# A change to a kernel

A Trainium2 kernel in Tile. Each change is traced through the code before it is run; then its result is given, and at the end why.

## The inputs

The reference program's inputs, by name, type and shape:

~~~text
x: float32 [4096, 512]
adj: float32 [4096, 4096]
L0_gnn_Wq: float32 [512, 512]
L0_gnn_bq: float32 [512]
L0_gnn_Wk: float32 [512, 512]
L0_gnn_bk: float32 [512]
L0_gnn_Wv: float32 [512, 512]
L0_gnn_bv: float32 [512]
L1_gnn_W1: float32 [512, 128]
L1_gnn_b1: float32 [128]
L1_gnn_W2: float32 [128, 512]
L1_gnn_b2: float32 [512]
~~~

## The kernel

This version passes the check below.

~~~python
import math
from collections import defaultdict
from contextlib import ExitStack
import concourse.bass as bass
import concourse.tile as tile
from concourse import mybir
from concourse.bass import ts
from concourse.masks import make_identity
from concourse._compat import with_exitstack
F32 = mybir.dt.float32
AF = mybir.ActivationFunctionType
ALU = mybir.AluOpType
AX = mybir.AxisListType
PSUM = bass.MemoryType.PSUM
DRAM = bass.MemoryType.DRAM
P = 128
W = 512
CW = 1024
@with_exitstack
def tile_graph_attention_then_gcn(
    ctx: ExitStack,
    tc: tile.TileContext,
    x: bass.AP,
    xT: bass.AP,
    adj: bass.AP,
    adjT: bass.AP,
    wqT: bass.AP,
    wkT: bass.AP,
    wvT: bass.AP,
    bq: bass.AP,
    bk: bass.AP,
    bv: bass.AP,
    w1: bass.AP,
    b1: bass.AP,
    w2: bass.AP,
    b2: bass.AP,
    out: bass.AP,
):
    nc = tc.nc
    N, D = x.shape
    H = w1.shape[1]
    NT = N // P
    ND = D // P
    NG = N // W
    NP = NT // 2
    HW = W // 2
    NCK = N // CW
    PER = W // P
    HALF_SCALE = 0.5 / math.sqrt(D)
    EPS = 1e-5
    ctx.enter_context(tc.manual_schedule())
    const = ctx.enter_context(tc.tile_pool(name="const", bufs=1))
    dram = ctx.enter_context(tc.tile_pool(name="dram", bufs=1, space=DRAM))
    psum = ctx.enter_context(tc.tile_pool(name="psum", bufs=2, space=PSUM))
    ident = const.tile([P, P], F32, name="ident")
    ones = const.tile([P, P], F32, name="ones")
    half_t = const.tile([P, 1], F32, name="half_t")
    bq_t = const.tile([P, ND], F32, name="bq_t")
    bk_t = const.tile([P, ND], F32, name="bk_t")
    b1_t = const.tile([P, 2], F32, name="b1_t")
    t_sb = const.tile([P, NT, H], F32, name="t_sb")
    c_sb = const.tile([P, NT], F32, name="c_sb")
    c0_t = const.tile([P, 1], F32, name="c0_t")
    ub_t = const.tile([P, ND], F32, name="ub_t")
    u_d = [dram.tile([P, 7, 2, HW], F32, name=f"u_d{g}") for g in range(NG)]
    s_d = {
        (k, d): dram.tile([P, 2, 2, P], F32, name=f"s_d{k}_{d}")
        for k in range(4)
        for d in range(NG)
    }
    BLOCKS = ((0, 2), (2, 4), (4, 8), (8, 12), (12, 16))
    xs_d = {a: dram.tile([P, 4, b - a, 2 * P], F32, name=f"xs_d{a}") for a, b in BLOCKS}
    x1_d = [dram.tile([P, 2, D], F32, name=f"x1_d{i}") for i in range(NT // 2)]
    utp = ctx.enter_context(tc.tile_pool(name="utp", bufs=8, side="right"))
    att = ctx.enter_context(ExitStack())
    sap = att.enter_context(tc.tile_pool(name="sap", bufs=8, side="right"))
    accp = att.enter_context(tc.tile_pool(name="accp", bufs=1, side="right"))
    bcp = att.enter_context(tc.tile_pool(name="bcp", bufs=1, side="right"))
    small = att.enter_context(tc.tile_pool(name="small", bufs=4, side="right"))
    xnp = att.enter_context(tc.tile_pool(name="xnp", bufs=3, side="right"))
    form = ExitStack()
    mp = form.enter_context(tc.tile_pool(name="mp", bufs=1, side="right"))
    m_t = mp.tile([P, ND, D], F32, name="m_t")
    g_t = mp.tile([P, D], F32, name="g_t")
    xtp = form.enter_context(tc.tile_pool(name="xtp", bufs=2, side="right"))
    uop = form.enter_context(tc.tile_pool(name="uop", bufs=1, side="right"))
    def bank(tag, name, bufs=1):
        return psum.tile([P, W], F32, tag=tag, name=name, bufs=bufs)
    m_tags = ["m0", "m1"]
    def mbank(name):
        m_tags.append(m_tags.pop(0))
        return bank(m_tags[-1], name)
    S1, S2, S3, S4, A11, A12, A22 = range(7)
    B11, B21, B22, T1, T2, T3, T4 = range(7)
    B12 = T4
    OPERANDS = {1: (A11, B11), 2: (A12, B21), 3: (S4, B22), 4: (A22, T4), 5: (S1, T1),
                6: (S2, T2), 7: (S3, T3)}
    ORDER = (1, 2, 6, 7, 5, 4, 3)
    UT, UO, XTS, SA, S, XN, CB, MB, MACC, LACC, O, OT, RL, XR, T = ({} for _ in range(15))
    def load_xts(b):
        XTS[b] = xtp.tile([P, ND, W], F32, tag="xt", name=f"xt{b}")
        nc.sync.dma_start(XTS[b], xT[:, ts(b, W)].rearrange("(c p) i -> p c i", p=P))
    def u_products(b):
        ps = {}
        def one(o, c):
            def go():
                if c == 0:
                    ps[o] = bank("o", f"psu{b}_{o}", 4)
                nc.tensor.matmul(
                    ps[o], m_t[:, c, ts(o, P)], XTS[b][:, c, :], start=c == 0, stop=c == ND - 1
                )
                if c == ND - 1:
                    if o == 0:
                        if b:
                            UO[b] = uop.tile([P, 7, 2, HW], F32, tag="ut", name=f"uo{b}")
                        else:
                            for k in ORDER:
                                new_operand(0, k)
                    pair = (B11, B12) if o < 2 else (B21, B22)
                    if b:
                        to = UO[b][:, pair[0] : pair[1] + 1 : pair[1] - pair[0], o % 2, :]
                        todo = [(to, ps[o].rearrange("p (h i) -> p h i", h=2))]
                    else:
                        todo = [
                            (UT[0, pair[h]][:, o % 2, :], ps[o][:, ts(h, HW)]) for h in range(2)
                        ]
                    for to, src in todo:
                        nc.scalar.activation(
                            to, src, AF.Identity, bias=ub_t[:, o : o + 1], scale=HALF_SCALE
                        )
                    if o == ND - 1:
                        if b:
                            combine_u(nc.gpsimd, {k: UO[b][:, k] for k in range(7)})
                            nc.gpsimd.dma_start(u_d[b], UO[b])
                        else:
                            combine_u(nc.vector, {k: UT[0, k] for k in range(7)})
            return go
        return [one(o, c) for o in range(ND) for c in range(ND)]
    def combine_u(eng, ut):
        for out_, a, b_ in ((T1, B12, B11), (T2, B22, T1), (T3, B22, B12), (T4, B21, T2)):
            eng.tensor_tensor(ut[out_], ut[a], ut[b_], ALU.subtract)
    def new_operand(g, k):
        b = OPERANDS[k][1]
        UT[g, b] = utp.tile([P, 2, HW], F32, tag="ut", name=f"ut{g}_{b}")
        return b
    def load_operand(g, k):
        b = new_operand(g, k)
        nc.sync.dma_start(UT[g, b], u_d[g][:, b])
    PLAIN = {A11: (0, 0), A12: (2, 0), A22: (2, 1)}
    def plain(d, a):
        c, t = PLAIN[a]
        return XTS[d].rearrange("p c (t a j) -> p c t a j", t=2, j=P)[:, c : c + 2, t]
    def form_s(d):
        a11, a12, a22 = (plain(d, a) for a in (A11, A12, A22))
        a21 = XTS[d].rearrange("p c (t a j) -> p c t a j", t=2, j=P)[:, 0:2, 1]
        for a in (A11, A12, A22):
            SA[0, d, a] = plain(d, a)
        for a in (S1, S2, S3, S4):
            SA[0, d, a] = sap.tile([P, 2, 2, P], F32, tag="sa", name=f"sa0_{d}_{a}")
        s1, s2, s3, s4 = (SA[0, d, a] for a in (S1, S2, S3, S4))
        tt = nc.vector.tensor_tensor
        return [
            lambda: tt(s1, a21, a22, ALU.add),
            lambda: tt(s2, s1, a11, ALU.subtract),
            lambda: tt(s3, a11, a21, ALU.subtract),
            lambda: tt(s4, a12, s2, ALU.subtract),
        ]
    def store_s(d):
        for a in (S1, S2, S3, S4):
            nc.sync.dma_start(s_d[a, d], SA[0, d, a])
    def load_s(g, d, k):
        a = OPERANDS[k][0]
        SA[g, d, a] = sap.tile([P, 2, 2, P], F32, tag="sa", name=f"sa{g}_{d}_{a}")
        if a in PLAIN:
            c, t = PLAIN[a]
            src = xT[c * P : (c + 2) * P, d * W + t * 2 * P : d * W + (t + 1) * 2 * P]
            nc.sync.dma_start(
                SA[g, d, a].rearrange("p c a j -> p c (a j)"),
                src.rearrange("(c p) i -> p c i", p=P),
            )
        else:
            nc.sync.dma_start(SA[g, d, a], s_d[a, d])
    def sum_x(q):
        w = t_sb[:, ts(q % 3, 8), :].rearrange("p (a b) c -> p a (b c)", a=4)
        a11, a21, a12, a22 = (w[:, k] for k in range(4))
        nc.sync.dma_start(
            w.rearrange("p (t a) c -> p t (a c)", t=2),
            x[ts(q // 2, W), :].rearrange("(t j p) d -> j p t d", p=P, t=2)[q % 2],
        )
        def row_part(r):
            if q >= PER // 2:
                row_parts(q // 2 * PER + q % 2 + 2 * r, w[:, 2 * r : 2 * r + 2].rearrange("p a d -> p (a d)"))
        def add():
            tt = nc.gpsimd.tensor_tensor
            tt(a22, a21, a22, ALU.add)
            tt(a21, a21, a11, ALU.subtract)
            tt(a11, a22, a11, ALU.subtract)
            tt(a12, a12, a11, ALU.subtract)
        def store():
            a = max(a for a, _ in BLOCKS if a <= q)
            nc.gpsimd.dma_start(xs_d[a][:, :, q - a, :], w)
        T["sum_x", q] = row_part, add, store
    def begin_scores(g, d):
        S[g, d] = adjp.tile([P, 2, 2, W], F32, tag="adj", name=f"s{g}_{d}")
        s = S[g, d].rearrange("p t j i -> p (t j) i")
        nc.scalar.copy(s, CB[g].unsqueeze(1).to_broadcast([P, 4, W]))
    def add_scores(g, d):
        s = S[g, d].rearrange("p t j i -> p (t j) i")
        nc.gpsimd.dma_start(
            s,
            adjT[ts(d, 4 * P), ts(g, W)].rearrange("(t p) i -> p t i", p=P),
            accum_op=ALU.add,
        )
    def pair(g, q):
        return S[g, q // 2][:, :, q % 2]
    def spread(col, name):
        dg = sap.tile([P, PER, P], F32, tag="sa", name=f"diag{name}")
        nc.vector.tensor_tensor(
            dg,
            ident.unsqueeze(1).to_broadcast([P, PER, P]),
            col.unsqueeze(2).to_broadcast([P, PER, P]),
            ALU.mult,
        )
        T["diag", name] = dg
    def in_every_row(name, into):
        dg = T.pop(("diag", name))
        ps = mbank(f"bc{name}")
        nc.tensor.matmul(ps, ones, dg.rearrange("p r i -> p (r i)"), start=True, stop=True)
        nc.scalar.copy(into, ps)
    def load_rows(g):
        XR[g] = rowp.tile([P, PER, D], F32, tag="xr", name=f"xr{g}")
        nc.sync.dma_start(XR[g], x[ts(g, W), :].rearrange("(r p) d -> p r d", p=P))
    def row_parts(i, xr):
        product = t_sb[:, 24 : 24 + PER, :].rearrange("p a b -> p (a b)")
        nc.vector.scalar_tensor_tensor(
            product, xr, 1.0, g_t, ALU.mult, ALU.mult, accum_out=c_sb[:, i : i + 1]
        )
    def add_c0(g):
        c = c_sb[:, ts(g, PER)]
        nc.vector.tensor_scalar(c, c, c0_t, None, ALU.add)
        spread(c, f"c{g}")
    def row_consts(g):
        CB[g] = bcp.tile([P, W], F32, tag="cb", name=f"cb{g}")
        in_every_row(f"c{g}", CB[g])
    def qk(g, d, k, j):
        if k == 1 and j == 0:
            T["X"] = bank("x", f"X{g}_{d}")
        if k in (2, 7) and j == 0:
            T["Y"] = bank("y", f"Y{g}_{d}_{k}")
        a, b = OPERANDS[k]
        for c in range(2):
            nc.tensor.matmul(
                T["X" if k in (1, 6, 5, 3) else "Y"][:, ts(j, HW)],
                SA[g, d, a][:, c, j, :],
                UT[g, b][:, c, :],
                start=k in (1, 2, 7) and j == 0 and c == 0,
                stop=c == 1,
                skip_group_check=True,
            )
    def qk_read(g, d, k):
        ps = T["X" if k in (1, 6, 5, 3) else "Y"].rearrange("p (j i) -> p j i", j=2)
        h, i = {1: (0, 0), 2: (0, 0), 6: (1, 0), 7: (1, 1), 5: (1, 1), 4: (1, 0), 3: (0, 1)}[k]
        ck = S[g, d][:, h, :, ts(i, HW)]
        nc.vector.tensor_tensor(ck, ps, ck, ALU.add)
    def new_max(g, q, h):
        ck = pair(g, q)
        if q == 0:
            if h == 0:
                MACC[g] = accp.tile([P, W], F32, tag="macc", name=f"macc{g}")
                nc.vector.tensor_tensor(MACC[g], ck[:, 0, :], ck[:, 1, :], ALU.max)
        else:
            nc.vector.tensor_tensor(MACC[g], MACC[g], ck[:, h, :], ALU.max)
    def turn(acc, name):
        ps = mbank(name)
        for r in range(PER):
            nc.tensor.transpose(ps[:, ts(r, P)], acc[:, ts(r, P)], ident)
        return ps.rearrange("p (r j) -> p r j", j=P)
    def turn_max(g):
        ps = turn(MACC[g], f"mt{g}")
        m = small.tile([P, PER], F32, tag="m", name=f"m{g}")
        nc.vector.tensor_reduce(m, ps, AX.X, ALU.max)
        spread(m, f"m{g}")
    def spread_max(g):
        MB[g] = bcp.tile([P, W], F32, tag="mb", name=f"mb{g}")
        in_every_row(f"m{g}", MB[g])
    def shift(g, q, h):
        ck = pair(g, q)[:, h, :]
        nc.vector.tensor_tensor(ck, ck, MB[g], ALU.subtract)
    def exps(g, q):
        ck = pair(g, q)
        nc.scalar.activation(ck, ck, AF.Exp, scale=2.0)
    def sums(g, q):
        ck = pair(g, q)
        if q == 0:
            LACC[g] = accp.tile([P, W], F32, tag="lacc", name=f"lacc{g}")
            nc.gpsimd.tensor_tensor(LACC[g], ck[:, 0, :], ck[:, 1, :], ALU.add)
        else:
            for h in range(2):
                nc.gpsimd.tensor_tensor(LACC[g], LACC[g], ck[:, h, :], ALU.add)
    PHASES = [(g, a, b, k) for g in range(NG) for a, b in BLOCKS for k in ORDER]
    def load_x(n):
        g, a, b, k = PHASES[n]
        pool = xnp2 if n % 4 == 3 else xnp
        XN[n] = pool.tile([P, b - a, 2 * P], F32, tag="xn", name=f"xn{n}")
        plain = {1: (0, 0), 2: (1, 0), 4: (1, 1)}
        if k in plain:
            t, f = plain[k]
            src = x.rearrange("(d t j p) f -> t p d j f", p=P, t=2, j=2)[t]
            for d in range(a // 2, b // 2):
                nc.sync.dma_start(
                    XN[n][:, 2 * d - a : 2 * d - a + 2], src[:, d, :, ts(f, 2 * P)]
                )
        else:
            nc.sync.dma_start(XN[n], xs_d[a][:, {6: 0, 7: 1, 3: 2, 5: 3}[k]])
    def quarters(g, q):
        ck = pair(g, q)
        return ck[:, 0, :HW], ck[:, 0, HW:], ck[:, 1, :HW], ck[:, 1, HW:]
    def px_t2(g, q):
        b11, b12, _, b22 = quarters(g, q)
        nc.gpsimd.tensor_tensor(b12, b12, b11, ALU.subtract)
        nc.gpsimd.tensor_tensor(b12, b22, b12, ALU.subtract)
    def px_t34(g, q):
        b = pair(g, q)[:, :, :HW]
        t2 = pair(g, q)[:, 0, HW:].unsqueeze(1).to_broadcast([P, 2, HW])
        nc.vector.tensor_tensor(b, b, t2, ALU.subtract)
    def px_t1(g, q):
        _, t2, _, b22 = quarters(g, q)
        nc.vector.tensor_tensor(t2, b22, t2, ALU.subtract)
    px_reads = []
    def px_read(g, first, k):
        letter = "PX" if k in (1, 6, 5, 3) else "PY"
        ps = T[letter].rearrange("p (f i) -> p f i", f=2)
        f, i = {1: (0, 0), 2: (0, 0), 6: (1, 0), 7: (1, 1), 5: (1, 1), 4: (1, 0), 3: (0, 1)}[k]
        to = OT[g][:, 2 * f : 2 * f + 2, ts(i, HW)]
        def go():
            if first and k in (1, 6, 7, 3):
                nc.scalar.copy(to, ps)
            else:
                nc.vector.tensor_tensor(to, ps, to, ALU.add)
        px_reads.append((letter, go))
    def read_px(letters=("PX", "PY")):
        for one in list(px_reads):
            if one[0] in letters:
                px_reads.remove(one)
                one[1]()
    PX_US = 0.43
    def px_items(g):
        def one(n, q, f):
            _, a, b, k = PHASES[n]
            def go():
                if q == a and f == 0:
                    if n + 3 < len(PHASES):
                        load_x(n + 3)
                    if k in (6, 5, 3, 4):
                        read_px(("PY",) if k == 4 else ("PX",))
                    if k == 1 and a == 0:
                        OT[g] = rowp.tile([P, ND, W], F32, tag="ot", name=f"ot{g}")
                    if k in (1, 2, 7):
                        T["PX" if k == 1 else "PY"] = bank("o", f"p{n}", 4)
                begins = k in (1, 2, 7) and q == a
                nc.tensor.matmul(
                    T["PX" if k in (1, 6, 5, 3) else "PY"][:, ts(f, HW)],
                    XN[n][:, q - a, ts(f, P)],
                    quarters(g, q)[{1: 0, 2: 2, 6: 1, 7: 0, 5: 1, 4: 2, 3: 3}[k]],
                    start=begins and f == 0,
                    stop=q == b - 1,
                    skip_group_check=True,
                )
                if f == 1:
                    if k == 6:
                        px_t34(g, q)
                    if k == 7:
                        px_t1(g, q)
                    if q == b - 1:
                        px_read(g, a == 0, k)
            return PX_US, go
        return [
            one(n, q, f)
            for n, (g_, a, b, k) in enumerate(PHASES)
            if g_ == g
            for q in range(a, b)
            for f in range(2)
        ]
    def row_sums(g):
        ps = turn(LACC[g], f"l{g}")
        l = small.tile([P, PER], F32, tag="l", name=f"l{g}")
        nc.vector.tensor_reduce(l, ps, AX.X, ALU.add)
        RL[g] = small.tile([P, PER], F32, tag="rl", name=f"rl{g}")
        nc.vector.reciprocal(RL[g], l)
    def add_bv(g):
        xr = XR[g]
        for r in range(PER):
            nc.gpsimd.tensor_tensor(xr[:, r, :], xr[:, r, :], bv_t, ALU.add)
    def norm_stats(pool, r):
        stats = pool.tile([P, nc.vector.BN_STATS_DIM], F32, tag="stats", name="stats")
        nc.vector.bn_stats(stats, r)
        mv = pool.tile([P, nc.vector.BN_AGGR_DIM], F32, tag="mv", name="mv")
        nc.vector.bn_aggr(mv, stats)
        rstd = pool.tile([P, 1], F32, tag="rstd", name="rstd")
        nc.gpsimd.tensor_scalar(rstd, mv[:, 1:2], EPS, None, ALU.add)
        nc.gpsimd.tensor_tensor(rstd, rstd, half_t, ALU.pow)
        shift = pool.tile([P, 1], F32, tag="shift", name="shift")
        nc.gpsimd.tensor_scalar(shift, mv[:, 0:1], rstd, -1.0, ALU.mult, ALU.mult)
        return shift, rstd
    def norm_apply(r, shift, rstd):
        nc.scalar.activation(r, r, AF.Identity, bias=shift, scale=rstd)
    def layer_norm(pool, r):
        norm_apply(r, *norm_stats(pool, r))
    def rows_out(g, r, c):
        if c == 0 and r == 0:
            read_px()
        if c == 0:
            T["ro"] = mbank(f"x1_{g}_{r}")
        ps = T["ro"]
        nc.tensor.matmul(
            ps, OT[g][:, c, ts(r, P)], wv_t[:, c, :], start=c == 0, stop=c == ND - 1
        )
        if c == ND - 1:
            xr = XR[g][:, r, :]
            nc.vector.scalar_tensor_tensor(xr, ps, RL[g][:, r : r + 1], xr, ALU.mult, ALU.add)
            T["norm", g, r] = norm_stats(small, xr)
    def rows_norm(g, r):
        norm_apply(XR[g][:, r, :], *T.pop(("norm", g, r)))
    def add_b2(g, r):
        xb = sap.tile([P, D], F32, tag="sa", name=f"xb{g}_{r}")
        nc.gpsimd.tensor_tensor(xb, XR[g][:, r, :], b2_t, ALU.add)
        i = g * PER + r
        nc.gpsimd.dma_start(x1_d[i // 2][:, i % 2], xb)
    def project(g, r):
        ps = mbank(f"x1ps{g}_{r}")
        for c in range(ND):
            nc.tensor.transpose(ps[:, ts(c, P)], XR[g][:, r, ts(c, P)], ident)
        x1t = rowp.tile([P, ND, P], F32, tag="x1t", name=f"x1t{g}_{r}")
        nc.scalar.copy(x1t.rearrange("p c i -> p (c i)"), ps)
        T["x1t", g, r] = x1t
    def project2(g, r):
        x1t = T.pop(("x1t", g, r))
        ps = mbank(f"tps{g}_{r}")
        for c in range(ND):
            nc.tensor.matmul(
                ps[:, :H], x1t[:, c, :], w1_t[:, c, :], start=c == 0, stop=c == ND - 1
            )
        nc.vector.tensor_copy(t_sb[:, g * PER + r, :], ps[:, :H])
    def row_items(g, between):
        def item(us, f, *args):
            return us, lambda: f(*args)
        def out(r):
            return [item(0.86, rows_out, g, r, c) for c in range(ND)]
        def norm(r):
            return [item(0, rows_norm, g, r), item(0, add_b2, g, r)]
        def pro(r):
            return [item(0.44, project, g, r)]
        def pro2(r):
            return [item(0.9, project2, g, r)]
        w = between
        return [
            *out(0), *out(1), *norm(0), *out(2), *norm(1), *out(3), *norm(2), *w(2), *pro(0),
            *norm(3), *w(2), *pro(1), *w(2), *pro2(0), *w(2), *pro(2), *w(2), *pro2(1), *w(2),
            *pro(3), *w(2), *pro2(2), *w(4), *pro2(3),
        ]
    with tc.tile_pool(name="wqk", bufs=1) as wp:
        wk_t = wp.tile([P, ND, D], F32, name="wk_t")
        wq_t = wp.tile([P, ND, D], F32, name="wq_t")
        wk_n = wp.tile([P, ND, D], F32, name="wk_n")
        wq_n = wp.tile([P, ND, D], F32, name="wq_n")
        bq_r = wp.tile([P, W], F32, name="bq_r")
        bk_r = wp.tile([P, W], F32, name="bk_r")
        g_c = wp.tile([P, ND], F32, name="g_c")
        nc.scalar.dma_start(bk_t, bk)
        nc.scalar.dma_start(bq_t, bq)
        for w_t, wT in ((wq_t, wqT), (wk_t, wkT)):
            for o in range(2):
                nc.sync.dma_start(
                    w_t[:, :, ts(o, D // 2)],
                    wT.rearrange("(c p) o -> p c o", p=P)[:, :, ts(o, D // 2)],
                )
        make_identity(nc, ident)
        nc.gpsimd.memset(ones, 1.0)
        nc.gpsimd.memset(half_t, -0.5)
        load_xts(0)
        rows0 = t_sb[:, : PER * PER, :].rearrange("p (r a) b -> p r (a b)", r=PER)
        nc.sync.dma_start(rows0, x[:W, :].rearrange("(r p) d -> p r d", p=P))
        load_xts(1)
        for i in range(4):
            nc.gpsimd.dma_start(
                b1_t[ts(i // 2, H // 2), i % 2 : i % 2 + 1], b1[ts(i % 2, H // 2), :]
            )
        def evict(n, out_, in_):
            if n % 2:
                nc.vector.tensor_copy(out_, in_)
            else:
                nc.scalar.copy(out_, in_)
        def times(w_t, b_r, into):
            product = t_sb[:, 24 : 24 + PER, :].rearrange("p a b -> p (a b)")
            for c in range(into.shape[1]):
                nc.vector.scalar_tensor_tensor(
                    product,
                    w_t[:, c, :],
                    HALF_SCALE,
                    b_r,
                    ALU.mult,
                    ALU.mult,
                    accum_out=into[:, c : c + 1],
                )
        for name, b_t, b_r in (("bk", bk_t, bk_r), ("bq", bq_t, bq_r)):
            spread(b_t, name)
            in_every_row(name, b_r)
        for w_t, w_n in ((wq_t, wq_n), (wk_t, wk_n)):
            for o in range(ND):
                ps = bank("o", f"psw{o}", 4)
                for c in range(ND):
                    nc.tensor.transpose(ps[:, ts(c, P)], w_t[:, c, ts(o, P)], ident)
                evict(o, w_n[:, o, :], ps)
        times(wq_t, bk_r, g_c)
        spread(g_c, "g")
        times(wk_t, bq_r, ub_t)
        for a in range(ND):
            ps = bank("o", f"psm{a}", 4)
            for o in range(ND):
                nc.tensor.matmul(
                    ps, wq_n[:, o, ts(a, P)], wk_n[:, o, :], start=o == 0, stop=o == ND - 1
                )
            evict(a, m_t[:, a, :], ps)
            if a == 1:
                in_every_row("g", g_t)
                times(bq_r.unsqueeze(1), bk_r, c0_t)
                for r in range(PER):
                    row_parts(r, rows0[:, r, :])
                add_c0(0)
    SLOTS = 12
    adjp = ctx.enter_context(tc.tile_pool(name="adjp", bufs=SLOTS))
    first = u_products(0)
    for f in first[:ND]:
        f()
    row_consts(0)
    begin_scores(0, 0)
    add_scores(0, 0)
    for f in form_s(0):
        f()
    for f in first[ND:]:
        f()
    hooks = defaultdict(list)
    def at(unit, n, f, *args):
        n += unit * len(ORDER)
        hooks[n // len(ORDER), n % len(ORDER)].append(lambda: f(*args))
    def run(unit, n):
        for f in hooks.pop((unit, n), ()):
            f()
    work = {}
    work[0] = 11, [(0.86, f) for g in range(1, 6) for f in u_products(g)]
    work[11] = 7, [(0.86, f) for g in range(6, NG) for f in u_products(g)]
    for g in range(2, NG):
        at(max((g - 1) * ND * ND // 7 - 1, 0), 0, load_xts, g)
    formed = {}
    for d in range(NG):
        if d:
            at(2 * d - 2, 4, lambda d: formed.update({d: form_s(d)}), d)
            for n in range(4):
                at(2 * d - 2, 4 + 3 * n, lambda d, n: formed[d][n](), d, n)
        at(2 * d, 1, store_s, d)
    for q in range(NP):
        at(max(q - 1, 0), 0, sum_x, q)
        for r in range(2):
            at(q, 3 + 2 * r, lambda q, r: T["sum_x", q][0](r), q, r)
        at(q, 6, lambda q: T["sum_x", q][1](), q)
        at(q + 1, 2, lambda q: T["sum_x", q][2](), q)
    HH = H // 2
    ST = {}
    def left(src, a, q):
        t, h = {A11: (0, 0), A12: (1, 0), A22: (1, 1)}[a]
        return src[:, 2 * q + t, ts(h, HH)]
    def sums_of(src, into, half, qa, qb):
        if qa == half:
            for a in (S1, S2, S3, S4):
                into[a, half] = utp.tile([P, 2, HW], F32, tag="ut", name=f"st{len(into)}")
        v = src.rearrange("p (q t) (g h) -> p t g q h", t=2, g=2)[:, :, :, qa:qb]
        a11, a21, a12, a22 = (v[:, t, h] for t in range(2) for h in range(2))
        s1, s2, s3, s4 = (
            into[a, half].rearrange("p c (q h) -> p (c q) h", h=HH)[:, qa - half : qb - half]
            for a in (S1, S2, S3, S4)
        )
        tt = nc.gpsimd.tensor_tensor
        tt(s1, a21, a22, ALU.add)
        tt(s2, s1, a11, ALU.subtract)
        tt(s3, a11, a21, ALU.subtract)
        tt(s4, a12, s2, ALU.subtract)
    def sum_t(half, qa, qb):
        sums_of(t_sb, ST, half, qa, qb)
    ORDER1 = (1, 2, 6, 5, 7, 4, 3)
    BANKS = {1: "x", 2: "y", 6: "o", 5: "o", 7: "o", 4: "o", 3: "m0"}
    loads = []
    UNITS = []
    parts = []
    blocks = [(0, 0, 512), (0, 2048, 512), (1, 0, 512), (1, 2048, 256)]
    for n, (_, i0, w) in enumerate(blocks):
        pairs = 512 // w
        for q in range(0, NP, pairs):
            UNITS.append((n, q, pairs))
            for s in range(2):
                if pairs == 1:
                    loads.append((2 * q * P, 2, i0 + s * 2 * w, 2 * w))
                else:
                    loads.append((2 * (q + s) * P, 2, i0, 4 * w))
    i0 = 2048 + 1024
    for cols in (W, W // 2, W // 2):
        parts.append((i0, cols, len(loads)))
        per = 2048 // cols
        loads += [(j * P, per, i0, cols) for j in range(0, NT, per)]
        i0 += cols
    assert i0 == N
    CK, TT, BK = {}, {}, {}
    def load_to(u):
        while len(CK) < min(2 * u + 2, len(loads)):
            j, tiles, i, cols = loads[len(CK)]
            ck = adjp.tile([P, tiles, cols], F32, tag="adj", name=f"ck{len(CK)}")
            nc.sync.dma_start(
                ck, adjT[j : j + tiles * P, i : i + cols].rearrange("(t p) i -> p t i", p=P)
            )
            CK[len(CK)] = ck
    def right(u, i, half, b):
        pairs = UNITS[u][2]
        w = 512 // pairs
        m, s = (2 * u + half, 0) if pairs == 1 else (2 * u + i, half)
        if b in (T1, T3, T2):
            return TT[m][:, (T1, T3, T2).index(b), ts(s, w)]
        t, h = {B11: (0, 0), T4: (0, 1), B21: (1, 0), B22: (1, 1)}[b]
        return CK[m].rearrange("p t (s h w) -> p t s h w", h=2, w=w)[:, t, s, h]
    def b_side(u):
        def views(m):
            w = 512 // UNITS[u][2]
            v = CK[m].rearrange("p t (s h w) -> p t h s w", h=2, w=w)
            return v, TT[m].rearrange("p k (s w) -> p k s w", w=w)
        def t13(m):
            TT[m] = adjp.tile([P, 3, W], F32, tag="adj", name=f"tt{m}")
            v, t = views(m)
            nc.vector.tensor_tensor(t[:, :2], v[:, :, 1], v[:, 0], ALU.subtract)
        def t2(m):
            v, t = views(m)
            nc.vector.tensor_tensor(t[:, 2], v[:, 1, 1], t[:, 0], ALU.subtract)
        def t4(m):
            v, t = views(m)
            nc.vector.tensor_tensor(v[:, 0, 1], v[:, 1, 0], t[:, 2], ALU.subtract)
        return [lambda f=f, m=m: f(m) for f in (t13, t2, t4) for m in (2 * u, 2 * u + 1)]
    def open_block(n):
        w = blocks[n][2]
        BK[n] = {
            k: bank(BANKS[k], f"b{n}_{k}", 4 if BANKS[k] == "o" else 1)[:, :w] for k in (1, 2)
        }
    def product(u, k):
        n, q0, pairs = UNITS[u]
        if k not in BK[n]:
            w = blocks[n][2]
            BK[n][k] = bank(BANKS[k], f"b{n}_{k}", 4 if BANKS[k] == "o" else 1)[:, :w]
        src, sums = (h_sb, SH) if blocks[n][0] else (t_sb, ST)
        a, b = OPERANDS[k]
        for i in range(pairs):
            q = q0 + i
            if a in (A11, A12, A22):
                lhs = left(src, a, q)
            else:
                lhs = sums[a, q // 8 * 8].rearrange("p c (q h) -> p (c q) h", h=HH)[:, q % 8]
            for half in range(2):
                nc.tensor.matmul(
                    BK[n][k][ts(half, HH)],
                    lhs,
                    right(u, i, half, b),
                    start=q == 0,
                    stop=q == NP - 1,
                )
    def strassen(n, beside, done=()):
        w = blocks[n][2]
        mine = [u for u, (b, _, _) in enumerate(UNITS) if b == n]
        if n not in BK:
            open_block(n)
        def post(k):
            add = lambda to, a: nc.vector.tensor_tensor(to, BK[n][k], a, ALU.add)
            if k == 1:
                C[n] = [
                    pools[1].tile([P, 2 * w], F32, tag=c, name=f"{c}{n}", padded_shape=[P, 2 * W])
                    for c in ("cl", "ch")
                ]
            c11, c12, c21, c22 = (c[:, ts(i, w)] for c in C[n] for i in range(2))
            if k == 1:
                nc.scalar.copy(c21, BK[n][k])
            elif k == 2:
                add(c11, c21)
            elif k == 6:
                add(c21, c21)
            elif k == 5:
                add(c12, c21)
            elif k == 7:
                add(c22, c12)
                add(c21, c21)
            elif k == 4:
                add(c21, c21)
            else:
                add(c12, c12)
        for u in mine:
            load_to(u + 2)
            ahead = b_side(u + 1) if u + 1 < len(UNITS) else []
            for s, k in enumerate(ORDER1):
                if s < len(ahead):
                    ahead[s]()
                for f in beside.pop(7 * (u - mine[0]) + s, ()):
                    f()
                if (u, k) not in done:
                    product(u, k)
                if u == mine[-1]:
                    post(k)
        assert not beside
    C, SH, pools = {}, {}, []
    spare = [(u, k) for u in range(3) for k in (1, 2)]
    EARLY, MID, LATE = (1, 2, 4), (2, 4, 6), (3, 5, 6)
    PREP = [
        (1, LATE), (2, EARLY), (2, LATE), (3, MID), (4, EARLY), (4, LATE), (5, EARLY), (5, LATE),
        (6, MID), (7, MID), (8, EARLY), (8, LATE), (9, MID), (10, MID), (11, MID), (12, MID),
    ]
    for n in range(NG * NG * len(ORDER)):
        (g, d), k = divmod(n // len(ORDER), NG), ORDER[n % len(ORDER)]
        if g:
            unit, place = divmod(2 * (n - 5), len(ORDER))
            at(unit, place, load_s, g, d, k)
    for g in range(NG):
        s0 = g * NP
        s1 = s0 + NP
        if g:
            for n, k in enumerate(ORDER):
                at(s0 - 2 + (2 * n + 1) // 7, (2 * n + 1) % 7, load_operand, g, k)
            at(s0 - 2, 1, add_c0, g)
            at(s0 - 2, 3, row_consts, g)
        for q in range(NP):
            d, j = divmod(q, 2)
            if (g or d) and j == 0:
                at(s0 + q - 2, 4, begin_scores, g, d)
                at(s0 + q - 2, 5, add_scores, g, d)
            for h in range(2):
                n = 1 + 3 * (2 * j + h) if d < NP // 2 - 1 else 2 * j + h
                at(s0 + 2 * d + 2 + n // 7, n % 7, new_max, g, q, h)
            unit, (n0, n1, n2) = PREP[q]
            at(s1 + unit, n0, shift, g, q, 0)
            at(s1 + unit, n1, shift, g, q, 1)
            at(s1 + unit, n1, exps, g, q)
            at(s1 + unit, n2, sums, g, q)
            at(s1 + unit, n2, px_t2, g, q)
        at(s1, 5, turn_max, g)
        at(s1 + 1, 1, spread_max, g)
        if g < NG - 1:
            at(s1 + 13, 4, row_sums, g)
        at(s1 + 14, 0, load_rows, g)
        at(s1 + 15, 0, add_bv, g)
        px = px_items(g)
        if g == NG - 1:
            for n, (u, k) in enumerate(spare):
                px.insert((8, 14, 20, 26, 90, 150)[n], (0.86, lambda u=u, k=k: product(u, k)))
        if g:
            px.reverse()
            by = 3 if g == NG - 1 else 1
            items = row_items(g - 1, lambda n: [px.pop() for _ in range(n * by)])
            work[s1 + 1] = NP, items + px[::-1]
        else:
            work[s1 + 3] = NP - 2, px
    at(NP + 2, 3, load_x, 0)
    at(NP + 2, 4, load_x, 1)
    at(NP + 2, 5, load_x, 2)
    last_unit = (NG + 1) * NP + 1
    at(last_unit - 5, 0, lambda: [sum_t(0, 0, 8), sum_t(8, 8, 14)])
    at(NG * NP + 1, 0, load_to, 1)
    at(NG * NP + 7, 0, load_to, 2)
    for s_, f in enumerate(b_side(0)):
        at(last_unit - 4, 2 * s_, f)
    at(NG * NP + 1, 0, open_block, 0)
    todo, per_gap, owed = [], 0.0, 0.0
    for unit in range(last_unit):
        if unit == NP + 2:
            form.close()
            wvp = att.enter_context(tc.tile_pool(name="wvp", bufs=1, side="right"))
            bv_t = wvp.tile([P, D], F32, name="bv_t")
            b2_t = wvp.tile([P, D], F32, name="b2_t")
            wv_t = wvp.tile([P, ND, D], F32, name="wv_t")
            w1_t = wvp.tile([P, ND, H], F32, name="w1_t")
            rowp = att.enter_context(tc.tile_pool(name="rows", bufs=1, side="right"))
            xnp2 = att.enter_context(tc.tile_pool(name="xnp2", bufs=1, side="right"))
        if unit == NP + 6:
            nc.sync.dma_start(wv_t, wvT.rearrange("(c p) o -> p c o", p=P))
            nc.sync.dma_start(w1_t, w1.rearrange("(c p) h -> p c h", p=P))
            nc.sync.dma_start(bv_t, bv.to_broadcast([P, D]))
            nc.sync.dma_start(b2_t, b2.to_broadcast([P, D]))
        if unit in work:
            assert not todo
            units, todo = work.pop(unit)
            per_gap, owed = sum(us for us, _ in todo) / (units * len(ORDER)), 0.0
        for n in range(len(ORDER)):
            run(unit, n)
            g, place = divmod(unit * len(ORDER) + n, NP * len(ORDER))
            d, place = divmod(place, 2 * len(ORDER))
            k, j = ORDER[place // 2], place % 2
            ready = len(px_reads)
            if g < NG:
                qk(g, d, k, j)
                if j == 1:
                    qk_read(g, d, k)
            for _ in range(ready):
                px_reads.pop(0)[1]()
            owed += per_gap
            while todo and owed > 0.2:
                us, f = todo.pop(0)
                owed -= us
                f()
    assert not todo and not work
    assert not hooks
    g = NG - 1
    beside = defaultdict(list)
    def put(n, f, *args):
        beside[n].append(lambda: f(*args))
    m_tags[:] = ["m1"]
    put(3, read_px)
    put(3, row_sums, g)
    for r in range(PER):
        for c in range(ND):
            put(9 + 6 * r, rows_out, g, r, c)
        put(14 + 6 * r, rows_norm, g, r)
        put(14 + 6 * r, add_b2, g, r)
        put(35 + 6 * r, project, g, r)
        put(38 + 6 * r, project2, g, r)
    put(60, sum_t, 8, 14, 16)
    def last_pools():
        att.close()
        return [
            ctx.enter_context(tc.tile_pool(name=name, bufs=bufs, side="right"))
            for name, bufs in (("hp", 1), ("cp", 1), ("yp", 4), ("rows1", 6), ("small1", 4))
        ]
    put(61, lambda: pools.extend(last_pools()))
    strassen(0, beside, spare)
    hp, _, yp, rowp, small = pools
    h_sb = hp.tile([P, NT, H], F32, name="h_sb")
    w2_t = hp.tile([H, D], F32, name="w2_t")
    nc.gpsimd.dma_start(w2_t, w2)
    def relu(cs):
        for h, c in enumerate(cs):
            nc.scalar.activation(c, c, AF.Relu, bias=b1_t[:, h : h + 1])
    def h_rows(n, c, h, g):
        ps = mbank(f"hps{n}_{h}_{g}")
        for k in range(4):
            nc.tensor.transpose(ps[:, ts(k, P)], c[:, ts(4 * g + k, P)], ident)
        to = h_sb[:, ts(n, NT // 2), :].rearrange("p (s r) c -> p s r c", s=2)
        nc.scalar.copy(
            to[:, :, ts(g, 4), ts(h, HH)], ps.rearrange("p (r s c) -> p s r c", s=2, c=HH)
        )
    def beside_h(n, c, late):
        put(0, relu, c)
        for i in range(4):
            put(8 + 3 * i, h_rows, n, c[i // 2], i // 2, i % 2)
        put(late, sums_of, h_sb, SH, 8 * n, 8 * n, 8 * n + 8)
    beside_h(0, C[0], 58)
    strassen(1, beside)
    beside_h(1, C[1], 19)
    strassen(2, beside)
    XP, pending = {}, []
    def load_pair(i):
        if i < NT // 2:
            XP[i] = rowp.tile([P, 2, D], F32, tag="x1", name=f"xp{i}")
            nc.gpsimd.dma_start(XP[i], x1_d[i])
    def out_row(uT, i):
        if i % 2 == 0:
            load_pair(i // 2 + 4)
        ps = mbank(f"ops{i}")
        nc.tensor.matmul(ps, uT, w2_t, start=True, stop=True)
        y = XP[i // 2][:, i % 2]
        nc.vector.tensor_tensor(y, ps, y, ALU.add)
        layer_norm(small, y)
        nc.scalar.dma_start(out[ts(i, P), :], y)
    def rows_of(n, cs):
        _, i0, w = blocks[n]
        for s in range(2):
            y = yp.tile([P, 2 * w], F32, tag="y", name=f"y{n}_{s}", padded_shape=[P, 1024])
            for h, c in enumerate(cs):
                nc.scalar.dma_start(y[ts(h, HH)], c[ts(s, HH)])
            for r in range(2 * w // P):
                pending.append((y[:, ts(r, P)], i0 // P + s * (2 * w // P) + r))
    def some_rows(n):
        for _ in range(min(n, len(pending))):
            out_row(*pending.pop(0))
    put(0, rows_of, 2, C[2])
    for i in range(4):
        put(1, load_pair, i)
    for n in range(18, 54, 6):
        put(n, some_rows, 1)
    strassen(3, beside)
    m_tags[:] = ["m0", "m1"]
    for n, (i0, cols, ld) in enumerate(parts):
        acc = bank("o", f"acce{n}", 4)[:, :cols]
        per = 2048 // cols
        for j in range(NT):
            if j % (2 * per) == 0:
                load_to((ld + j // per) // 2 + 5)
            if n == 0 and j == 0:
                rows_of(3, C[3])
            if j % (2, 5, 10)[n] == (1, 3, 4)[n]:
                some_rows(1)
            nc.tensor.matmul(
                acc,
                h_sb[:, j, :],
                CK[ld + j // per][:, j % per, :],
                start=j == 0,
                stop=j == NT - 1,
            )
        uT = yp.tile([P, cols], F32, tag="y", name=f"uTe{n}", padded_shape=[P, 1024])
        nc.vector.tensor_copy(uT, acc)
        pending += [(uT[:, ts(r, P)], i0 // P + r) for r in range(cols // P)]
    some_rows(len(pending))
def kernel(**inputs):
    import numpy as np
    import concourse.bacc as bacc
    from concourse.bass_utils import run_bass_kernel_spmd
    a = {n: np.asarray(v) for n, v in inputs.items()}
    x, adj = a["x"], a["adj"]
    def columns(b):
        return b.reshape(-1, P).T
    laid_out = {
        "x": x,
        "xT": x.T,
        "adj": adj,
        "adjT": adj.T,
        "wqT": a["L0_gnn_Wq"].T,
        "wkT": a["L0_gnn_Wk"].T,
        "wvT": a["L0_gnn_Wv"].T,
        "bq": columns(a["L0_gnn_bq"]),
        "bk": columns(a["L0_gnn_bk"]),
        "bv": a["L0_gnn_bv"].reshape(1, -1),
        "w1": a["L1_gnn_W1"],
        "b1": a["L1_gnn_b1"].reshape(-1, 1),
        "w2": a["L1_gnn_W2"],
        "b2": a["L1_gnn_b2"].reshape(1, -1),
    }
    nc = bacc.Bacc("TRN2", target_bir_lowering=False, num_devices=1)
    arrays, args = {}, {}
    for name, v in laid_out.items():
        v = np.ascontiguousarray(v)
        arrays[f"in_{name}_dram"] = v
        args[name] = nc.dram_tensor(
            f"in_{name}_dram", v.shape, mybir.dt.from_np(v.dtype), kind="ExternalInput"
        ).ap()
    args["out"] = nc.dram_tensor("out_0_dram", x.shape, F32, kind="ExternalOutput").ap()
    with tile.TileContext(nc) as tc:
        tile_graph_attention_then_gcn(tc, **args)
    r = run_bass_kernel_spmd(nc, [arrays], core_ids=[0])
    return r.results[0]["out_0_dram"]
~~~

## The check

Each version is built for the chip and then run in the instruction-level simulator with its race detector on. The run must end, and the outputs must be finite and agree with the reference within bounds. A version can fail by a data race, a semaphore race, a deadlock, NaN or inf, wrong values, a read of memory that it has not written, or a refusal by the build. The simulator fills memory that was never written with NaN and refuses most reads of bytes that still belong to an earlier tile. Tile gives a tile its slot at its first write; tiles of one tag take their slots in the order in which the code first writes them, while other ready work may be reordered; a deadlock over slots is found when the kernel is built.

## Change 1, to the kernel above

~~~diff
--- before.py
+++ after.py
@@ -53,7 +53,7 @@
     dram = ctx.enter_context(tc.tile_pool(name="dram", bufs=1, space=DRAM))
     psum = ctx.enter_context(tc.tile_pool(name="psum", bufs=2, space=PSUM))
     ident = const.tile([P, P], F32, name="ident")
-    ones = const.tile([P, P], F32, name="ones")
+    ones = const.tile([P, 1], F32, name="ones")
     half_t = const.tile([P, 1], F32, name="half_t")
     bq_t = const.tile([P, ND], F32, name="bq_t")
     bk_t = const.tile([P, ND], F32, name="bk_t")
@@ -96,6 +96,9 @@
     OPERANDS = {1: (A11, B11), 2: (A12, B21), 3: (S4, B22), 4: (A22, T4), 5: (S1, T1),
                 6: (S2, T2), 7: (S3, T3)}
     ORDER = (1, 2, 6, 7, 5, 4, 3)
+    FAST_V = range(NG - 2)
+    QUARTER = {1: (0, 0), 2: (0, 0), 6: (1, 0), 7: (1, 1), 5: (1, 1), 4: (1, 0), 3: (0, 1)}
+    L = {}
     UT, UO, XTS, SA, S, XN, CB, MB, MACC, LACC, O, OT, RL, XR, T = ({} for _ in range(15))
     def load_xts(b):
         XTS[b] = xtp.tile([P, ND, W], F32, tag="xt", name=f"xt{b}")
@@ -225,7 +228,9 @@
     def in_every_row(name, into):
         dg = T.pop(("diag", name))
         ps = mbank(f"bc{name}")
-        nc.tensor.matmul(ps, ones, dg.rearrange("p r i -> p (r i)"), start=True, stop=True)
+        nc.tensor.matmul(
+            ps, ones.to_broadcast([P, P]), dg.rearrange("p r i -> p (r i)"), start=True, stop=True
+        )
         nc.scalar.copy(into, ps)
     def load_rows(g):
         XR[g] = rowp.tile([P, PER, D], F32, tag="xr", name=f"xr{g}")
@@ -386,18 +391,26 @@
         l = small.tile([P, PER], F32, tag="l", name=f"l{g}")
         nc.vector.tensor_reduce(l, ps, AX.X, ALU.add)
         RL[g] = small.tile([P, PER], F32, tag="rl", name=f"rl{g}")
-        nc.vector.reciprocal(RL[g], l)
+        if g in FAST_V:
+            L[g] = l
+            nc.vector.scalar_tensor_tensor(RL[g], l, EPS, l, ALU.mult, ALU.mult)
+        else:
+            nc.vector.reciprocal(RL[g], l)
     def add_bv(g):
         xr = XR[g]
         for r in range(PER):
             nc.gpsimd.tensor_tensor(xr[:, r, :], xr[:, r, :], bv_t, ALU.add)
-    def norm_stats(pool, r):
+            if g in FAST_V:
+                nc.scalar.activation(
+                    xr[:, r, :], xr[:, r, :], AF.Copy, scale=L[g][:, r : r + 1]
+                )
+    def norm_stats(pool, r, eps=EPS):
         stats = pool.tile([P, nc.vector.BN_STATS_DIM], F32, tag="stats", name="stats")
         nc.vector.bn_stats(stats, r)
         mv = pool.tile([P, nc.vector.BN_AGGR_DIM], F32, tag="mv", name="mv")
         nc.vector.bn_aggr(mv, stats)
         rstd = pool.tile([P, 1], F32, tag="rstd", name="rstd")
-        nc.gpsimd.tensor_scalar(rstd, mv[:, 1:2], EPS, None, ALU.add)
+        nc.gpsimd.tensor_scalar(rstd, mv[:, 1:2], eps, None, ALU.add)
         nc.gpsimd.tensor_tensor(rstd, rstd, half_t, ALU.pow)
         shift = pool.tile([P, 1], F32, tag="shift", name="shift")
         nc.gpsimd.tensor_scalar(shift, mv[:, 0:1], rstd, -1.0, ALU.mult, ALU.mult)
@@ -419,6 +432,50 @@
             xr = XR[g][:, r, :]
             nc.vector.scalar_tensor_tensor(xr, ps, RL[g][:, r : r + 1], xr, ALU.mult, ALU.add)
             T["norm", g, r] = norm_stats(small, xr)
+    def rows_out_fast(g, k, j):
+        ot = OT[g].rearrange("p (f c) (h i) -> p f h c i", f=2, h=2)
+        a11, a12, a21, a22 = (ot[:, f, h] for h in range(2) for f in range(2))
+        tt = nc.vector.tensor_tensor
+        def read(k):
+            ps = T["VX" if k in (1, 6, 5, 3) else "VY"].rearrange("p (j o) -> p j o", j=2)
+            h, i = QUARTER[k]
+            to = XR[g][:, 2 * h : 2 * h + 2, ts(i, HW)]
+            tt(to, ps, to, ALU.add)
+        def stats(*rs):
+            for r in rs:
+                T["norm", g, r] = norm_stats(small, XR[g][:, r, :], RL[g][:, r : r + 1])
+        if (k, j) == (1, 0):
+            read_px()
+            T["s3"] = rowp.tile([P, 2, HW], F32, tag="x1t", name=f"s3_{g}")
+            tt(T["s3"], a11, a21, ALU.subtract)
+            tt(a21, a21, a22, ALU.add)
+        if j == 0 and k in (1, 2, 7):
+            if k == 7:
+                m_tags.append(m_tags.pop(0))
+            T["VX" if k == 1 else "VY"] = mbank(f"v{g}_{k}")
+        lhs = {1: a11, 2: a12, 6: a11, 7: T["s3"], 5: a21, 4: a22, 3: a12}[k]
+        for c in range(2):
+            nc.tensor.matmul(
+                T["VX" if k in (1, 6, 5, 3) else "VY"][:, ts(j, HW)],
+                lhs[:, c, ts(j, P)],
+                WV[OPERANDS[k][1]][:, c, :],
+                start=k in (1, 2, 7) and j == 0 and c == 0,
+                stop=c == 1,
+                skip_group_check=True,
+            )
+        n = ORDER.index(k)
+        if j == 0 and n:
+            read(ORDER[n - 1])
+            if k == 2:
+                tt(a11, a21, a11, ALU.subtract)
+            if k == 6:
+                tt(a12, a12, a11, ALU.subtract)
+            if k == 3:
+                stats(2, 3)
+        if (k, j) == (3, 1):
+            T["last", g] = lambda: (read(3), stats(0, 1))
+    def rows_last(g):
+        T.pop(("last", g))()
     def rows_norm(g, r):
         norm_apply(XR[g][:, r, :], *T.pop(("norm", g, r)))
     def add_b2(g, r):
@@ -453,6 +510,13 @@
         def pro2(r):
             return [item(0.9, project2, g, r)]
         w = between
+        if g in FAST_V:
+            return [
+                *(item(0.86, rows_out_fast, g, k, j) for k in ORDER for j in range(2)),
+                *w(1), item(0, rows_last, g), *norm(2), *norm(3), *w(2), *pro(2), *norm(0), *w(2),
+                *pro(3), *norm(1), *w(2), *pro2(2), *w(2), *pro(0), *w(2), *pro2(3), *w(2),
+                *pro(1), *w(2), *pro2(0), *w(4), *pro2(1),
+            ]
         return [
             *out(0), *out(1), *norm(0), *out(2), *norm(1), *out(3), *norm(2), *w(2), *pro(0),
             *norm(3), *w(2), *pro(1), *w(2), *pro2(0), *w(2), *pro(2), *w(2), *pro2(1), *w(2),
@@ -778,6 +842,10 @@
             b2_t = wvp.tile([P, D], F32, name="b2_t")
             wv_t = wvp.tile([P, ND, D], F32, name="wv_t")
             w1_t = wvp.tile([P, ND, H], F32, name="w1_t")
+            wvs_t = wvp.tile([P, 3, 2, HW], F32, name="wvs_t")
+            v = wv_t.rearrange("p (f c) (h o) -> p f h c o", f=2, h=2)
+            WV = {B11: v[:, 0, 0], T3: v[:, 0, 1], B21: v[:, 1, 0], B22: v[:, 1, 1]}
+            WV.update({b: wvs_t[:, n] for n, b in enumerate((T1, T2, T4))})
             rowp = att.enter_context(tc.tile_pool(name="rows", bufs=1, side="right"))
             xnp2 = att.enter_context(tc.tile_pool(name="xnp2", bufs=1, side="right"))
         if unit == NP + 6:
@@ -785,6 +853,14 @@
             nc.sync.dma_start(w1_t, w1.rearrange("(c p) h -> p c h", p=P))
             nc.sync.dma_start(bv_t, bv.to_broadcast([P, D]))
             nc.sync.dma_start(b2_t, b2.to_broadcast([P, D]))
+        if unit == NP + 10:
+            b12 = WV[T3]
+            for to, a, b_ in (
+                (T1, b12, B11), (T2, WV[B22], T1), (T3, WV[B22], None), (T4, WV[B21], T2)
+            ):
+                nc.gpsimd.tensor_tensor(WV[to], a, b12 if b_ is None else WV[b_], ALU.subtract)
+        if unit == max(FAST_V) * NP + 2 * NP + 14:
+            nc.sync.dma_start(WV[T3], wvT[: 2 * P, HW:].rearrange("(c p) o -> p c o", p=P))
         if unit in work:
             assert not todo
             units, todo = work.pop(unit)
~~~

### Trace

1. Hunks in order.
 - `ones` shrinks to `[P, 1]`.
 - `FAST_V`, `QUARTER` and `L` are added. D = 512 and N = 4096 fit `BLOCKS` and the layouts, giving NG = 8, NT = 32, NP = 16, ND = 4, so `FAST_V` is 0..5.
 - `in_every_row` feeds `ones.to_broadcast([P, P])` as the stationary operand.
 - `row_sums` keeps `l` and writes `RL = EPS*l*l`. `add_bv` scales XR by l. `norm_stats` takes an `eps`.
 - `rows_out_fast` and `rows_last` are added. They use PSUM tags m0/m1 through `mbank`, and tag "x1t" for `s3`.
 - `row_items` gets a fast list.
 - `wvs_t` and the `WV` views are allocated, combined at unit NP+10 = 26, and T3's quarter is reloaded at unit 5*16+32+14 = 126.

2. `ones.to_broadcast([P, P])`: does anything write the bytes read? `nc.gpsimd.memset(ones, 1.0)` fills the single column, and a step of 0 along the free dimension reads it 128 times. The partition dimension still steps one row. No cited rule forbids a zero step on fp32 weights, though the Trainium skill does not say so outright. A small doubt remains.

3. Space after `form.close()`, in bytes per partition, taking small tiles as 32 bytes each.
 - const: 512 + 32 + 16384 + 128 + six tiles of 32 = 17248.
 - utp 16384, sap 16384, accp 4096, bcp 4096.
 - small: 7 tags * 4 * 32 = 896.
 - xnp: 3 * 4096 = 12288.
 - wvp: 2048 + 2048 + 8192 + 2048 + 6144 = 20480.
 - rowp: 8192 + 8192 + 2048 = 18432. xnp2: 4096.
 - adjp: 12 * 8192 = 98304.
 The sum is 212704. The Trainium skill's SBUF page leaves about 208 KiB, about 212,800 bytes, after the descriptor scratch, so only about 100 bytes remain. With the old `ones` the sum would be 213184. The shrink is what makes it fit, if the padding is as assumed.

4. Is the arithmetic of the scaled rows right? XR becomes l*(x+bv), and the unnormalised product is added. Mean scales by l and variance by l squared, so an eps of EPS*l*l gives the same normalised row. `tensor_scalar(rstd, mv[:, 1:2], eps, ...)` takes `RL[g][:, r : r + 1]`, a `[P, 1]` operand, which is a legal pointer scalar. `row_sums` at (s1+13, 4) precedes `add_bv` at (s1+15, 0), so `L[g]` exists.

5. WV values. T1 = B12-B11, T2 = B22-T1, T3 = B22-B12 written over B12 after T1 has read it, T4 = B21-T2. The load is at unit 22, the sums at 26, and the first fast rows at unit s1(1)+1 = 33. The last fast rows (g = 5) start at s1(6)+1 = 113, the reload is at 126, and the plain rows of g = 6 start at 129. The order agrees.

6. `s3` in tag "x1t": [P, 2, 256] is 2048 bytes, equal to x1t. Its last reader is k = 7, j = 1, before `pro(2)`'s copy. That closes. `pro(3)` precedes `pro2(2)` with one slot, so the ScalarE copy waits for the matmuls of `project2(g, 2)`. The two `w(2)` items between them are px items 5 and 6, of k = 2 in block (0, 2). These read quarter 2 after exponentials already issued, so they need nothing behind that copy.

7. PSUM tags for VX and VY. `mbank` rotates a list of two: `m_tags.append(m_tags.pop(0))`, returning the last, each tag with `bufs=1`. VX is taken at k = 1, j = 0. VY is taken at k = 2, j = 0, and again at k = 7 after an extra rotation. VX lives through k = 6, 5 and 3 until `read(3)` in `T["last", g]`. Is any other `mbank` call made between VX and the first VY?

8. The main loop, unit s1+1 (g ≥ 1, rows of g-1). The list costs 224*0.43 = 96.32 for px, 14*0.86 = 12.04 for rows, 4*0.44 + 4*0.9 = 5.36 for projections, 113.72 in all. `per_gap` = 113.72/(16*7) = 1.015.
 - n = 0: owed 1.015, one item popped (k = 1, j = 0), owed 0.155. `while todo and owed > 0.2` stops.
 - n = 1: `run(unit, n)` comes first, with the hook `at(s1 + 1, 1, spread_max, g)`. Then (k = 1, j = 1), owed 0.31.
 - n = 2: owed 1.33, item (k = 2, j = 0).
 So `spread_max` falls between VX and VY.

9. `spread_max` calls `in_every_row`, which calls `mbank(f"bc{name}")`. Call VX's tag m0, with the list then [m1, m0]. The broadcast bank takes m1, leaving [m0, m1]. VY then takes m0. Parity does not matter, since with two tags the second call after VX always returns VX's own tag. No other `mbank` hook lies at slots 0 to 2: `turn_max` is at (s1, 5), `row_consts` of the next group at (s1-2, 3), and `row_sums` at (s1+13, 4).

10. Can VY's first write get m0? The slot frees only after every access of VX, and those of k = 6, 5 and 3 come later in the code. On TensorE, VY's k = 2 matmul stands before VX's k = 6 matmul, so the queue blocks itself.

11. Could reordering save it? `read(5)` from VX adds into rows 2..3, columns 256.., the same XR bytes that `read(7)` from VY writes first, since QUARTER[7] and QUARTER[5] are both (1, 1). So VX's release needs `read(5)`, which needs `read(7)`, which needs the k = 7 bank. That bank is also m0: the list after VY is [m1, m0], the extra rotation gives [m0, m1], and `mbank` returns m0. It is first written after the k = 2 VY. The cycle holds on every order.

12. Did the old rows meet this? `rows_out` holds one bank `T["ro"]` at a time, so a broadcast in between takes the other tag and the next row waits for a bank whose reads are already issued. Only the fast version keeps a bank live across a hook and then takes a second one beside it.

13. Weighing: the slot cycle first appears at g = 1 (rows of group 0, unit 33) and is certain on every schedule. The zero-step weights and the margin of about 100 bytes are only possible refusals. The values would be right if the kernel ran. The forecast is a deadlock over the single-buffer PSUM tag shared by VX and VY, found when the kernel is built.

Verdict before the run: it deadlocks (chance of passing: 5 in 100).

### Result

The version deadlocked.

~~~text
DeadlockException: Deadlock detected!
Tile sa2_1_6_2341 (needed by I-2342, InstDMACopy from kernel.py::180) is waiting for a slot of tag 'sa' of pool 'sap' (bufs=8); all of that tag's slots are held by sa2_0_0_2195, sa2_0_3_2227, sa2_0_6_2209, sa2_1_0_2319, sa2_1_1_2285, sa2_1_2_2305, sa2_1_4_2243, sa2_1_5_2268.
Tile v0_2_2295 (needed by I-2296, InstMatmult from kernel.py::458) is waiting for a slot of tag 'm0' of pool 'psum' (bufs=1); all of that tag's slots are held by v0_1_2282.
If the tiles on a line above must be live at the same time, raise bufs= for their tag or give some of them another tag.
  line 1020, in kernel: with tile.TileContext(nc) as tc:
~~~

## Trying a fix

Steps 8 to 11 found this fault: `v0_2` waits for the single 'm0' slot held by `v0_1`, because `spread_max` rotates `m_tags` between them. The `sap` line with `sa2_1_6` follows from the stopped TensorE queue. A repair must keep every other `mbank` call outside the fast rows.

~~~diff
--- before.py
+++ after.py
@@ -808,5 +808,5 @@
             at(s1 + unit, n2, px_t2, g, q)
         at(s1, 5, turn_max, g)
-        at(s1 + 1, 1, spread_max, g)
+        at(s1 + 1, 0, spread_max, g)
         if g < NG - 1:
             at(s1 + 13, 4, row_sums, g)
~~~

At slot 0 the hook runs before the first row item, so VX and VY take different tags and k = 7 reuses VY's tag. `turn_max` still comes two slots earlier, and the first `shift` three slots later. No other bank hook falls before `rows_last`. Pool `sap`, with two `xb` tiles close together beside about six operands, and the margin of about 100 bytes remain as smaller risks. Passing is likely. Chance of passing: 84 in 100.

The patched version passed the check.

The run confirms that taking the broadcast bank before VX ends the deadlock; no chip ran the patched version. It cures the fault and gives up one slot of distance between `turn_max` and `spread_max`. The tries' "A repair must keep every other `mbank` call outside the fast rows" is too strong: `rows_out_fast` could instead record VX's tag and give VY the other one, which would replace its fixed rotation at k = 7.

## Why change 1 failed

A tag with `bufs=1` has one slot, held until the last access of its tile, so two tiles that are live together need different tags. The rule comes from the code's `bufs=1` and the checker's slot rule. Before the change `rows_out` held one bank at a time, and its next row waited only for reads already issued, so a call of `mbank` in between did no harm.

On a chip. The build stops while the instructions are being ordered, so no program exists and nothing reaches a chip.

The trace in hindsight. Steps 7 to 11 decided it, naming m0 and the hook between VX and VY.

Step 8 is false in "n = 2: owed 1.33, item (k = 2, j = 0)". At n = 1 owed is 0.155 + 1.015 = 1.17, and 0.31 after (k = 1, j = 1). That is above 0.2, so (k = 2, j = 0) also runs at n = 1. It still follows `spread_max`.

The pass settles the doubts of steps 2 and 3 for the check: the patched version keeps the zero-step `ones` and the same tiles, and it builds and runs.

To carry over. When a change keeps two tiles live from a helper that rotates single-slot tags, list every hook that calls the helper between the two takes; with two tags, one extra call gives the second tile the first one's bank.
